# A change to a kernel

A Trainium2 kernel in raw Bass. Each change is traced through the code before it is run; then its result is given, and at the end why.

## The inputs

The reference program's inputs, by name, type and shape:

~~~text
x: float32 [64, 64, 128]
ctx_1024: float32 [64, 64, 128]
L0_attn_w_qkv: float32 [384, 128]
L0_attn_w_out: float32 [128, 128]
L0_xattn_q_w: float32 [128, 128]
L0_xattn_q_b: float32 [128]
L0_xattn_k_w: float32 [128, 128]
L0_xattn_k_b: float32 [128]
L0_xattn_v_w: float32 [128, 128]
L0_xattn_v_b: float32 [128]
L0_xattn_o_w: float32 [128, 128]
L0_xattn_o_b: float32 [128]
L0_ffn_router_w: float32 [128, 8]
L0_ffn_w1: float32 [8, 128, 128]
L0_ffn_w2: float32 [8, 128, 128]
L0_ffn_shared_gate_up: float32 [128, 256]
L0_ffn_shared_down: float32 [128, 128]
L0_ffn_shared_gate_w: float32 [128, 1]
~~~

## The kernel

This version passes the check below. Parts that the changes do not touch are left out, as marked.

~~~python
from contextlib import ExitStack
import numpy as np
import concourse.bass as bass
from concourse import mybir
ALU = mybir.AluOpType
ACT = mybir.ActivationFunctionType
F32 = mybir.dt.float32
F16 = mybir.dt.float16
BF16 = mybir.dt.bfloat16
AX_X = mybir.AxisListType.X
P = 128
D = 128
H, DH, S = 16, 8, 64
TOKENS = 64 * S
TILES = 4
G = TILES * P
NG = TOKENS // G
E = 8
PAIRS = H // 2
BANKS = 8
MASKED = -1.0e30
EPS = 1e-5
SCALE = float(DH) ** -0.5
INV_SCALE = 64.0
W_QA, W_KA, W_VA, W_QB, W_QBR, W_KB, W_KBR, W_VB = range(8)
W_1 = 8
W_GATE, W_UP = W_1 + E, W_1 + E + 1
W_2 = W_UP + 1
W_DOWN = W_2 + E
W_OA = W_DOWN + 1
W_OB = W_OA + 4
NW = W_OB + 4
ROUTER = 16
ROWS, BLOCKS = 16 * 3, 16 * 12
STACK = ROWS + BLOCKS
N_LOADS = 8
ZERO_FILLS = 5
def decoder_layer(nc, x, x_t, ctx_t, weights, router, row_consts, biases, c_ident, c_masks,
                  c_den_ones, c_spread, c_own_head, out):
    ctx = ExitStack()
    with ctx:
        def sb(name, shape, dt=F32):
            return ctx.enter_context(nc.sbuf_tensor(name, shape, dt))
        def sem(name):
            return ctx.enter_context(nc.semaphore(name))
        w = sb("w", [P, NW, D])
        rw = sb("rw", [P, E + 1])
        rows3 = sb("rows3", [P, 3, D])
        bias = sb("bias", [P, 4])
        ident = sb("ident", [P, P])
        masks = sb("masks", [P, 4, S], BF16)
        den_ones = sb("den_ones", [P, 8, 32])
        spread = sb("spread", [P, 8, P], F16)
        own_head = sb("own_head", [P, P])
        half_neg = sb("half_neg", [P, TILES])
        warm = sb("warm", [P, 1])
        seg = sb("seg", [P, TILES, E])
        xt = sb("xt", [P, G])
        ct = sb("ct", [P, G])
        xn = sb("xn", [P, TILES, D])
        split = {n: sb("split_" + n, [P, 2, G], F16) for n in ("qA", "kA", "qB", "kB")}
        q_rows = {a: sb("q_rows" + a, [P, 4, G], F16) for a in "AB"}
        k_rows = {a: sb("k_rows" + a, [P, 4, G], F16) for a in "AB"}
        q_block = {a: sb("q_block" + a, [P, 4, 4, G], F16) for a in "AB"}
        k_block = {a: sb("k_block" + a, [P, 4, 4, G], F16) for a in "AB"}
        v_block = {a: sb("v_block" + a, [P, TILES, PAIRS, 32]) for a in "AB"}
        neg_max = {a: sb("neg_max" + a, [P, TILES, H]) for a in "AB"}
        neg_max_t = {a: sb("neg_max_t" + a, [H, G], F16) for a in "AB"}
        probs = sb("probs", [P, 2, H * S])
        ctx_raw = sb("ctx_raw", [P, TILES, 256])
        inv_den = sb("inv_den", [P, P])
        inv_own = sb("inv_own", [P, P])
        inv_hi, inv_lo = sb("inv_hi", [P, P], F16), sb("inv_lo", [P, P], F16)
        ctx_n = sb("ctx_n", [P, TILES, 2, 2, S])
        ctx_s = sb("ctx_s", [P, TILES, 2, S])
        roped = sb("roped", [P, 2, G])
        rope_sum = sb("rope_sum", [P, G])
        res = sb("res", [P, TILES, D])
        stats = sb("stats", [P, TILES, 6])
        mean_var = sb("mean_var", [P, TILES, 2])
        rstd = sb("rstd", [P, TILES])
        veps = sb("veps", [P, TILES])
        eps = sb("eps", [P, TILES])
        x1 = sb("x1", [P, TILES, D])
        x1b = sb("x1b", [P, TILES, D])
        x1t = sb("x1t", [P, G])
        x2 = sb("x2", [P, TILES, D])
        x2t = sb("x2t", [P, G])
        x3 = sb("x3", [P, TILES, D])
        logit = sb("logit", [P, TILES, E + 1])
        top = sb("top", [P, TILES, 8])
        small = [sb(f"small{k}", [P, TILES, E]) for k in range(6)]
        col = [sb(f"col{k}", [P, TILES]) for k in range(4)]
        gate = sb("gate", [P, TILES, E + 1])
        act_h = sb("act_h", [P, 2, G])
        sh_h = sb("sh_h", [P, G])
        moe_sum = sb("moe_sum", [P, TILES, D])
        bank = [ctx.enter_context(nc.psum_tensor(f"bank{i}", [P, 512], F32)) for i in range(BANKS)]
        scratch = {a: nc.dram_tensor("split_" + a, [4, P, G], F16).ap() for a in "AB"}
        score_bank, t_bank = bank[0:2], bank[2:4]
        ctx_bank, y_bank, den_bank, side_bank = bank[4], bank[5], bank[6], bank[7]
        expert_bank = bank[4:6]
        def per_attention(name):
            return {a: sem(name + a) for a in "AB"}
        loaded, pool_const = sem("weights_loaded"), sem("pool_const")
        zeroed = per_attention("zeroed")
# ... lines 107 to 122 left out
        inv_step, inv_ready = per_attention("inv_step"), per_attention("inv_ready")
        spread_written, ctx_n_ready = per_attention("spread_written"), per_attention("ctx_n_ready")
        ctx_s_ready = per_attention("ctx_s_ready")
        y_written, x_turned, xt_ready = (per_attention("y_written"), per_attention("x_turned"),
                                         per_attention("xt_ready"))
        norms = "ABC"
        res_ready, rstd_ready, normed = ({a: sem(name + a) for a in norms}
                                         for name in ("res_ready", "rstd_ready", "normed"))
        stats_ready, var_ready = ({a: sem(name + a) for a in norms} for name in ("stats_ready", "var_ready"))
        veps_ready = {a: sem("veps_ready" + a) for a in norms}
        biased = sem("biased")
        logits_written, logit_ready, exp_ready = sem("logits_written"), sem("logit_ready"), sem("exp_ready")
        router_step, gates_ready = sem("router_step"), sem("gates_ready")
        h_written, silu_ready = sem("h_written"), sem("silu_ready")
        up_written, sh_ready = sem("up_written"), sem("sh_ready")
        x3_free = sem("x3_free")
        expert_written, expert_added = sem("expert_written"), sem("expert_added")
        block = ctx.enter_context(nc.Block())
        def steps(step, eng):
            step(0, a=True, b=False, c=False, nxt=True)
            step(1, a=True, b=True, c=False, nxt=True)
            with eng.Fori(2, NG - 1) as n:
                step(n, a=True, b=True, c=True, nxt=True)
            step(NG - 1, a=True, b=True, c=True, nxt=False)
            step(NG, a=False, b=True, c=True, nxt=False)
            step(NG + 1, a=False, b=False, c=True, nxt=False)
        @block.sync
        def _(sp):
# ... lines 151 to 153 left out
            def other_loads():
                sp.dma_start(w[:, W_QB:W_1], weights[:, W_QB:W_1]).then_inc(loaded, 16)
                sp.dma_start(w[:, W_OA:NW], weights[:, W_OA:NW]).then_inc(loaded, 16)
                for dst, src in ((rows3, row_consts), (bias, biases), (masks, c_masks), (den_ones, c_den_ones),
                                 (spread, c_spread), (own_head, c_own_head)):
                    sp.dma_start(dst[:], src).then_inc(loaded, 16)
                sp.dma_start(ct[:], ctx_t[0]).then_inc(ct_in, 16)
                sp.dma_start(xn[:], x[0]).then_inc(xn_in, 16)
            def expert_loads():
                sp.dma_start(rw[:], router).then_inc(experts_in, 16)
                sp.dma_start(w[:, W_1:W_OA], weights[:, W_1:W_OA]).then_inc(experts_in, 16)
            def carry(n):
                if not isinstance(n, int):
                    sp.sem_inc(carried, 1)
            def stack_rows(a, part):
                base, order, rows, done = ((0, (0, 0, 1), q_rows, scores_stacked) if part == "q" else
                                           (2, (0, 1, 0), k_rows, t_stacked))
                for s, hl in enumerate(order):
                    src = scratch[a][base + hl].rearrange("(g r) t -> r g t", g=4)
                    sp.dma_start(rows[a][32 * s:32 * s + 32], src).then_inc(done[a], 16)
            def stack_blocks(a, part):
                base, order, blocks, done = ((0, (0, 0, 1), q_block, t_stacked) if part == "q" else
                                             (2, (0, 1, 0), k_block, scores_stacked))
                for s, hl in enumerate(order):
                    src = scratch[a][base + hl].rearrange("(g r) t -> r g t", g=4)
                    for r in range(4):
                        sp.dma_start(blocks[a][32 * s + 8 * r:32 * s + 8 * r + 8, :, r, :],
                                     src[8 * r:8 * r + 8]).then_inc(done[a], 16)
            def spill(a, part):
                base = 0 if part == "q" else 2
                sp.dma_start(scratch[a][base:base + 2].rearrange("s p t -> p s t"),
                             split[part + a][:]).then_inc(spilled[a], 16)
            def maxima(a):
                for r in range(4):
                    sp.dma_start(q_block[a][96 + r:97 + r, :, r, :],
                                 neg_max_t[a][4 * r:4 * r + 4]).then_inc(max_stacked[a], 16)
            def step(n, a, b, c, nxt):
# ... lines 191 to 235 left out
                if nxt:
                    sp.wait_ge(res_ready["A"], n + 1)
                    carry(n)
                    sp.dma_start(xn[:], x[n + 1]).then_inc(xn_in, 16)
# ... lines 240 to 265 left out
        def _(pool):
# ... lines 267 to 274 left out
            def rope_sum_and_lo(n, part, k):
                pool.wait_ge(roped_ready, 4 * n + 2 * k)
                pool.tensor_tensor(rope_sum[:], roped[:, 0, :], roped[:, 1, :], ALU.add)\
                    .then_inc(rope_sum_ready, 1)
                pool.wait_ge(rope_sum_ready, 2 * n + k)
                pool.wait_ge(hi_ready["B"], 2 * n + k)
                pool.tensor_tensor(split[part + "B"][:, 1, :], rope_sum[:], split[part + "B"][:, 0, :],
                                   ALU.subtract).then_inc(split_ready["B"], 1)
            def inverse_root(n, j):
                pool.wait_ge(var_ready[j], 4 * n + 4)
                pool.tensor_tensor(veps[:], mean_var[:, :, 1], eps[:], ALU.add).then_inc(veps_ready[j], 1)
                pool.wait_ge(veps_ready[j], n + 1)
                pool.tensor_tensor(rstd[:], veps[:], half_neg[:], ALU.pow).then_inc(rstd_ready[j], 1)
            def bias_residual(n):
                pool.wait_ge(normed["A"], n + 1)
                pool.tensor_tensor(x1b[:], x1[:], rows3[:, 1:2, :].to_broadcast([P, TILES, D]), ALU.add)\
                    .then_inc(biased, 1)
            def step(n, a, b, c, nxt):
                m, k = n - 1, n - 2
                if not b and not c:
                    pool.wait_ge(loaded, 16 * N_LOADS)
                if a:
                    rope_sum_and_lo(n, "k", 1)
                    inverse_root(n, "A")
                    rope_sum_and_lo(n, "q", 2)
                if b:
                    inverse_root(m, "B")
                    pool.wait_ge(res_ready["B"], m + 1)
                if a:
                    bias_residual(n)
                if c:
                    inverse_root(k, "C")
                    pool.wait_ge(normed["C"], k + 1)
                    pool.dma_start(out[k], x3[:]).then_inc(stored, 16)
                    pool.wait_ge(stored, 16 * k + 16)
                    pool.sem_inc(x3_free, 1)
# ... lines 311 to 313 left out
        def _(pe):
            def project(slot, moving):
                return pe.matmul(side_bank[:, :], w[:, slot, :], moving, start=True, stop=True)
            def project_v(slot, source):
                for t in range(TILES):
                    mm = pe.matmul(side_bank[:, t * P:(t + 1) * P], source[:, t * P:(t + 1) * P],
                                   w[:, slot, :], start=True, stop=True)
                return mm
            def turn(dst, source):
                for t in range(TILES):
                    mm = pe.transpose(dst[:, t * P:(t + 1) * P], source(t), ident[:])
                return mm
# ... lines 326 to 339 left out
            def scores(n, a, t):
                for half in range(2):
                    if t > 0:
                        pe.wait_ge(max_ready[a], 8 * n + 2 * t + half - 1)
                    half_scores(score_bank[half], t, half, a, q_rows, k_block, masks[:, 2, :])\
                        .then_inc(scores_written[a], 1)
            def turn_maxima(n, a):
                pe.wait_ge(max_ready[a], 8 * n + 8)
                for t in range(TILES):
                    mm = pe.transpose(side_bank[0:H, t * P:(t + 1) * P], neg_max[a][:, t, :], ident[:])
                mm.then_inc(max_turned[a], 1)
            def t_scores(n, a, t):
                if t == 0:
                    pe.wait_ge(max_stacked[a], 64 * n + 64)
                for half in range(2):
                    if t > 0:
                        pe.wait_ge(probs_ready[a], 8 * n + 2 * t + half - 1)
                    half_scores(t_bank[half], t, half, a, k_rows, q_block, masks[:, 3, :])\
                        .then_inc(t_written[a], 1)
            def context(n, a, t):
                for i in range(2):
                    pe.wait_ge(probs_ready[a], 8 * n + 2 * t + i + 1)
                    if t == 2 and i == 0:
                        pe.wait_ge(ctx_kept[a], 2 * n + 1)
                    pairs = range(4 * i, 4 * i + 4)
                    for p in pairs:
                        c, at = p % 4, (t % 2) * 256 + i * P
                        mo = pe.matmul(ctx_bank[32 * c:32 * c + 32, at:at + P], v_block[a][:, t, p, :],
                                       probs[:, t % 2, p * P:(p + 1) * P], start=True, stop=True,
                                       skip_group_check=True)
                    if t % 2 == 1 and i == 1:
                        mo.then_inc(ctx_written[a], 1)
                    for p in pairs:
                        c = p % 4
                        md = pe.matmul(den_bank[32 * c:32 * c + 32, 0:P], den_ones[:, 2 * t + i, :],
                                       probs[:, t % 2, p * P:(p + 1) * P], start=(t == 0 and i == 0),
                                       stop=(t == TILES - 1 and i == 1), skip_group_check=True)
                md.then_inc(probs_used[a], 1)
            def spread_sums(n, a, u):
                if u == 0:
                    pe.wait_ge(inv_ready[a], 2 * n + 2)
                else:
                    pe.wait_ge(ctx_n_ready[a], 2 * n + 1)
                for k in range(4):
                    for part in (inv_hi, inv_lo):
                        mm = pe.matmul(y_bank[:, k * P:(k + 1) * P], spread[:, 4 * u + k, :], part[:],
                                       start=(part is inv_hi), stop=(part is inv_lo))
                mm.then_inc(spread_written[a], 1)
            def out_project(n, a, slot):
                pe.wait_ge(ctx_s_ready[a], 2 * n + 2)
                for t in range(TILES):
                    for i in range(2):
                        for b in range(2):
                            mm = pe.matmul(y_bank[64 * b:64 * b + 64, t * P:(t + 1) * P],
                                           ctx_s[:, t, i, :], w[:, slot + 2 * i + b, :],
                                           start=(i == 0), stop=(i == 1), skip_group_check=True)
                mm.then_inc(y_written[a], 1)
            def expert(n, e):
                if e < E:
                    pe.wait_ge(silu_ready, (E + 1) * n + e + 1)
                    source = act_h[:, e % 2, :]
                else:
                    pe.wait_ge(sh_ready, n + 1)
                    source = sh_h[:]
                if e == 0:
                    pe.wait_ge(ctx_kept["B"], 2 * n + 2)
                elif e == 1:
                    pe.wait_ge(res_ready["B"], n + 1)
                elif e < 6:
                    pe.wait_ge(expert_added, (E + 1) * n + e - 1)
                else:
                    pe.wait_ge(expert_added, (E + 1) * n + e)
                out_bank = expert_bank[e % 2 if e < 6 else 0]
                for t in range(TILES):
                    mm = pe.matmul(out_bank[:, t * P:(t + 1) * P], source[:, t * P:(t + 1) * P],
                                   w[:, W_2 + e, :], start=True, stop=True)
                mm.then_inc(expert_written, 1)
            def hidden(n, e):
                if e >= 2:
                    pe.wait_ge(silu_ready, (E + 1) * n + e - 1)
                pe.matmul(t_bank[e % 2][:, :], w[:, W_1 + e, :], x2t[:], start=True, stop=True)\
                  .then_inc(h_written, 1)
            def up(n):
                pe.wait_ge(silu_ready, (E + 1) * n + E)
                pe.matmul(t_bank[1][:, :], w[:, W_UP, :], x2t[:], start=True, stop=True)\
                  .then_inc(up_written, 1)
            def step(n, a, b, c, nxt):
                m, k = n - 1, n - 2
                if c:
                    hidden(k, 0)
                    hidden(k, 1)
                if a and b:
                    pe.wait_ge(v_placed["A"], 2 * n + 2)
                    turn_maxima(n, "A")
                if nxt:
                    pe.wait_ge(xt_in, 16 * n + 16)
                    pe.wait_ge(max_t_ready["A"], n + 1)
                    project(W_QA, xt[:]).then_inc(q_written["A"], 1)
                if c:
                    expert(k, 0)
                    hidden(k, 2)
                if b:
                    pe.wait_ge(scores_stacked["B"], STACK * m + STACK)
                    if a:
                        pe.wait_ge(max_ready["A"], 8 * n + 8)
                    scores(m, "B", 0)
                if c:
                    expert(k, 1)
                    hidden(k, 3)
                if nxt:
                    pe.wait_ge(split_ready["A"], 2 * n + 3)
                    project(W_KA, xt[:]).then_inc(k_written["A"], 1)
                if b:
                    scores(m, "B", 1)
                if c:
                    expert(k, 2)
                    hidden(k, 4)
                if b:
                    scores(m, "B", 2)
                if c:
                    expert(k, 3)
                    hidden(k, 5)
                if b:
                    scores(m, "B", 3)
                if c:
                    expert(k, 4)
                if b:
                    if nxt:
                        pe.wait_ge(split_ready["A"], 2 * n + 4)
                    elif a:
                        pe.wait_ge(max_t_ready["A"], n + 1)
                    turn_maxima(m, "B")
                if c:
                    expert(k, 5)
                if a:
                    pe.wait_ge(t_stacked["A"], STACK * n + STACK)
                    t_scores(n, "A", 0)
                    t_scores(n, "A", 1)
                    pe.wait_ge(v_placed["A"], 2 * n + 2)
                    if c:
                        pe.wait_ge(expert_added, (E + 1) * k + 6)
                    context(n, "A", 0)
                    t_scores(n, "A", 2)
                    context(n, "A", 1)
                    t_scores(n, "A", 3)
                    if b:
                        pe.wait_ge(max_t_ready["B"], m + 1)
                    elif nxt:
                        pe.wait_ge(split_ready["A"], 2 * n + 4)
                    pe.wait_ge(ct_in, 16 * n + 16)
                    project(W_KB, ct[:]).then_inc(k_written["B"], 1)
                    context(n, "A", 2)
                if b:
                    if a:
                        pe.wait_ge(probs_ready["A"], 8 * n + 8)
                    elif c:
                        pe.wait_ge(expert_added, (E + 1) * k + 6)
                    pe.wait_ge(t_stacked["B"], STACK * m + STACK)
                    t_scores(m, "B", 0)
                if a:
                    context(n, "A", 3)
                    pe.wait_ge(roped_ready, 4 * n + 1)
                    project(W_KBR, ct[:]).then_inc(k_written["B"], 1)
                if b:
                    t_scores(m, "B", 1)
                    if a:
                        pe.wait_ge(ctx_kept["A"], 2 * n + 2)
                        pe.wait_ge(inv_step["A"], 2 * n + 1)
                    context(m, "B", 0)
                if a:
                    spread_sums(n, "A", 0)
                if b:
                    t_scores(m, "B", 2)
                    context(m, "B", 1)
                if a:
                    spread_sums(n, "A", 1)
                if b:
                    t_scores(m, "B", 3)
                    context(m, "B", 2)
                if a:
                    out_project(n, "A", W_OA)
                if b:
                    context(m, "B", 3)
                if a:
                    pe.wait_ge(roped_ready, 4 * n + 2)
                    project_v(W_VB, ct).then_inc(v_written["B"], 1)
                if c:
                    if b:
                        pe.wait_ge(probs_ready["B"], 8 * m + 8)
                    hidden(k, 6)
                    hidden(k, 7)
                if b:
                    if a:
                        pe.wait_ge(res_ready["A"], n + 1)
                    spread_sums(m, "B", 0)
                if a:
                    pe.wait_ge(normed["A"], n + 1)
                    turn(den_bank, lambda t: x1[:, t, :]).then_inc(x_turned["A"], 1)
                if c:
                    if b:
                        pe.wait_ge(ctx_kept["B"], 2 * m + 2)
                    expert(k, 6)
                if b:
                    spread_sums(m, "B", 1)
                if a:
                    pe.wait_ge(v_placed["B"], 2 * n + 2)
                    pe.wait_ge(xt_ready["A"], n + 1)
                    project(W_QB, x1t[:]).then_inc(q_written["B"], 1)
                if c:
                    hidden(k, 8)
                if nxt:
                    pe.wait_ge(scores_stacked["A"], STACK * n + 2 * STACK)
                    if b:
                        pe.wait_ge(max_ready["B"], 8 * m + 8)
                    else:
                        pe.wait_ge(max_ready["A"], 8 * n + 8)
                    scores(n + 1, "A", 0)
                if a:
                    pe.wait_ge(roped_ready, 4 * n + 3)
                    project(W_QBR, x1t[:]).then_inc(q_written["B"], 1)
                if nxt:
                    scores(n + 1, "A", 1)
                if c:
                    up(k)
                    expert(k, 7)
                if b:
                    out_project(m, "B", W_OB)
                if nxt:
                    scores(n + 1, "A", 2)
                if c:
                    expert(k, 8)
                if nxt:
                    pe.wait_ge(roped_ready, 4 * n + 4)
                    project_v(W_VA, xt).then_inc(v_written["A"], 1)
                if b:
                    pe.wait_ge(normed["B"], m + 1)
                    turn(t_bank[0], lambda t: x2[:, t, :]).then_inc(x_turned["B"], 1)
                if nxt:
                    scores(n + 1, "A", 3)
                if b:
                    if not c:
                        pe.wait_ge(experts_in, 32)
                    pe.wait_ge(xt_ready["B"], m + 1)
                    for t in range(TILES):
                        mm = pe.matmul(den_bank[:, t * (E + 1):(t + 1) * (E + 1)],
                                       x2t[:, t * P:(t + 1) * P], rw[:], start=True, stop=True)
                    mm.then_inc(logits_written, 1)
            pe.wait_ge(first_in, 48)
            project(W_QA, xt[:]).then_inc(q_written["A"], 1)
            pe.wait_ge(split_ready["A"], 1)
            project(W_KA, xt[:]).then_inc(k_written["A"], 1)
            pe.wait_ge(split_ready["A"], 2)
            project_v(W_VA, xt).then_inc(v_written["A"], 1)
            pe.wait_ge(v_placed["A"], 2)
            pe.wait_ge(zeroed["A"], ZERO_FILLS)
            pe.wait_ge(scores_stacked["A"], STACK)
            for t in range(TILES):
                scores(0, "A", t)
            turn_maxima(0, "A")
            pe.wait_ge(zeroed["B"], ZERO_FILLS)
            pe.wait_ge(loaded, 16 * N_LOADS)
            steps(step, pe)
        @block.scalar
        def _(act):
            def hi_part(part):
                act.copy(split[part + "A"][:, 0, :], side_bank[:, :]).then_inc(hi_ready["A"], 1)
            def maxima(a):
                act.copy(neg_max_t[a][:], side_bank[0:H, :]).then_inc(max_t_ready[a], 1)
            def exps(n, a, t):
                for half in range(2):
                    act.wait_ge(t_written[a], 8 * n + 2 * t + half + 1)
                    act.activation(probs[:, t % 2, half * 512:half * 512 + 512], t_bank[half][:, :],
                                   ACT.Exp, scale=SCALE).then_inc(probs_ready[a], 1)
            def keep_context(n, a, u):
                act.wait_ge(ctx_written[a], 2 * n + u + 1)
                act.copy(ctx_raw[:, 2 * u:2 * u + 2, :].rearrange("p t c -> p (t c)"), ctx_bank[:, :])\
                   .then_inc(ctx_kept[a], 1)
            def load_table(function):
                act.activation(warm[:], half_neg[:, 0:1], function).then_inc(warm_written, 1)
            def silu(n, e):
                act.wait_ge(h_written, (E + 1) * n + e + 1)
                if e >= 2:
                    act.wait_ge(expert_written, (E + 1) * n + e - 1)
                act.activation(act_h[:, e % 2, :], t_bank[e % 2][:, :], ACT.Silu).then_inc(silu_ready, 1)
            def step(n, a, b, c, nxt):
                m, k = n - 1, n - 2
                if nxt:
                    act.wait_ge(v_written["A"], n + 1)
                    if not isinstance(n, int):
                        act.sem_inc(carried_act, 1)
                    act.dma_start(xt[:], x_t[n + 1]).then_inc(xt_in, 16)
                if c:
                    silu(k, 0)
                if a:
                    act.wait_ge(max_turned["A"], n + 1)
                    maxima("A")
                if nxt:
                    act.wait_ge(spilled["A"], 32 * n + 32)
                    act.wait_ge(q_written["A"], n + 2)
                    hi_part("q")
                if c:
                    silu(k, 1)
                    silu(k, 2)
                    silu(k, 3)
                if nxt:
                    act.wait_ge(k_written["A"], n + 2)
# ... lines 646 to 650 left out
                if b:
                    act.wait_ge(max_turned["B"], m + 1)
                    maxima("B")
                if a:
                    exps(n, "A", 0)
                    exps(n, "A", 1)
                    act.wait_ge(probs_used["A"], 4 * n + 1)
                    exps(n, "A", 2)
                    keep_context(n, "A", 0)
                    act.wait_ge(probs_used["A"], 4 * n + 2)
                    exps(n, "A", 3)
                if b:
                    if a:
                        act.wait_ge(probs_used["A"], 4 * n + 3)
                    exps(m, "B", 0)
                if a:
                    keep_context(n, "A", 1)
                if b:
                    if a:
                        act.wait_ge(probs_used["A"], 4 * n + 4)
                    exps(m, "B", 1)
                if b:
                    act.wait_ge(probs_used["B"], 4 * m + 1)
                    exps(m, "B", 2)
                if a:
                    act.wait_ge(rope_sum_ready, 2 * n + 1)
                    if b:
                        act.wait_ge(spilled["B"], 32 * n)
                    act.copy(split["kB"][:, 0, :], rope_sum[:]).then_inc(hi_ready["B"], 1)
                if b:
                    if a:
                        act.wait_ge(ctx_n_ready["A"], 2 * n + 2)
                    keep_context(m, "B", 0)
                    act.wait_ge(probs_used["B"], 4 * m + 2)
                    exps(m, "B", 3)
                    if c:
                        load_table(ACT.Silu)
                    keep_context(m, "B", 1)
                if c:
                    silu(k, 6)
                    silu(k, 7)
                if a:
                    act.wait_ge(x_turned["A"], n + 1)
                    act.copy(x1t[:], den_bank[:, :]).then_inc(xt_ready["A"], 1)
                if c:
                    silu(k, 8)
                if a:
                    act.wait_ge(rope_sum_ready, 2 * n + 2)
                    act.copy(split["qB"][:, 0, :], rope_sum[:]).then_inc(hi_ready["B"], 1)
                if b:
                    act.wait_ge(x_turned["B"], m + 1)
                    act.copy(x2t[:], t_bank[0][:, :]).then_inc(xt_ready["B"], 1)
                    act.wait_ge(logit_ready, m + 1)
                    act.activation(small[0][:], small[1][:], ACT.Exp).then_inc(exp_ready, 1)
                    act.activation(col[0][:].unsqueeze(2), logit[:, :, E:E + 1], ACT.Exp, scale=-1.0)\
                       .then_inc(exp_ready, 1)
            act.wait_ge(q_written["A"], 1)
            hi_part("q")
            act.wait_ge(k_written["A"], 1)
            hi_part("k")
            steps(step, act)
        @block.vector
        def _(dve):
            def lo_part(part):
                buf = split[part + "A"]
                dve.tensor_tensor(buf[:, 1, :], side_bank[:, :], buf[:, 0, :], ALU.subtract)\
                   .then_inc(split_ready["A"], 1)
            def place_v(a):
                for b in range(2):
                    dst = v_block[a][64 * b:64 * b + 64, :, :, 16 * b:16 * b + 16]
                    src = side_bank[64 * b:64 * b + 64, :].rearrange("p (t c d) -> p t c d", t=TILES, d=16)
                    if a == "A":
                        dve.tensor_copy(dst, src).then_inc(v_placed[a], 1)
                    else:
                        bv = rows3[64 * b:64 * b + 64, 0, :].rearrange("p (c d) -> p c d", d=16)
                        for t in range(TILES):
                            ins = dve.tensor_tensor(dst[:, t], src[:, t], bv, ALU.add)
                        ins.then_inc(v_placed[a], 1)
            def rotate(s, col_b):
                dve.scalar_tensor_tensor(
                    out=roped[:, s, :].rearrange("p (b s) -> p b s", s=S),
                    in0=side_bank[:, :].rearrange("p (b s) -> p b s", s=S),
                    scalar=bias[:, col_b:col_b + 1],
                    in1=rows3[:, 2:3, S * s:S * s + S].to_broadcast([P, G // S, S]),
                    op0=ALU.add, op1=ALU.mult).then_inc(roped_ready, 1)
            def maxima(n, a, t):
                for half in range(2):
                    dve.wait_ge(scores_written[a], 8 * n + 2 * t + half + 1)
                    dve.tensor_reduce(
                        neg_max[a][:, t, :].rearrange("p (r g) -> p g r", r=4)[:, 2 * half:2 * half + 2, :],
                        score_bank[half][:, :].rearrange("p (g r k) -> p g r k", g=2, k=S),
                        AX_X, ALU.max, negate=True).then_inc(max_ready[a], 1)
            def inverse_sums(n, a):
                dve.wait_ge(probs_used[a], 4 * n + 4)
                dve.reciprocal(inv_den[:], den_bank[:, 0:P]).then_inc(inv_step[a], 1)
                dve.wait_ge(inv_step[a], 2 * n + 1)
                dve.tensor_tensor(inv_own[:], inv_den[:], own_head[:], ALU.mult).then_inc(inv_step[a], 1)
                dve.wait_ge(inv_step[a], 2 * n + 2)
                dve.tensor_copy(inv_hi[:], inv_own[:]).then_inc(inv_ready[a], 1)
                dve.wait_ge(inv_ready[a], 2 * n + 1)
                dve.tensor_tensor(inv_lo[:], inv_own[:], inv_hi[:], ALU.subtract).then_inc(inv_ready[a], 1)
            def normalise(n, a, u):
                tiles = slice(2 * u, 2 * u + 2)
                dve.wait_ge(ctx_kept[a], 2 * n + u + 1)
                dve.wait_ge(spread_written[a], 2 * n + u + 1)
                dve.tensor_tensor(ctx_n[:, tiles].rearrange("p t i r q -> p (t i r q)"), y_bank[:, :],
                                  ctx_raw[:, tiles, :].rearrange("p t c -> p (t c)"),
                                  ALU.mult).then_inc(ctx_n_ready[a], 1)
                dve.wait_ge(ctx_n_ready[a], 2 * n + u + 1)
                dve.tensor_tensor(ctx_s[:, tiles], ctx_n[:, tiles, :, 0, :], ctx_n[:, tiles, :, 1, :],
                                  ALU.add).then_inc(ctx_s_ready[a], 1)
            def statistics(n, j, source):
                for t in range(TILES):
                    dve.bn_stats(stats[:, t, :], source[:, t, :]).then_inc(stats_ready[j], 1)
                dve.wait_ge(stats_ready[j], 4 * n + 4)
                if not isinstance(n, int):
                    dve.sem_inc(carried, 1)
                for t in range(TILES):
                    dve.bn_aggr(mean_var[:, t, :], stats[:, t, :]).then_inc(var_ready[j], 1)
            def normed_rows(n, j, source, dst):
                dve.wait_ge(rstd_ready[j], n + 1)
                for t in range(TILES):
                    ins = dve.tensor_scalar(dst[:, t, :], source[:, t, :], mean_var[:, t, 0:1],
                                            rstd[:, t:t + 1], ALU.subtract, ALU.mult)
                ins.then_inc(normed[j], 1)
            def add_residual(n, j, residual):
                dve.wait_ge(y_written[j], n + 1)
                dve.tensor_tensor(res[:].rearrange("p t d -> p (t d)"), y_bank[:, :],
                                  residual[:].rearrange("p t d -> p (t d)"), ALU.add)\
                   .then_inc(res_ready[j], 1)
                dve.wait_ge(res_ready[j], n + 1)
                statistics(n, j, res)
            def bc(a):
                return a.to_broadcast([P, TILES, E])
            def router_gates(n):
                done = [0]
                def chain(ins):
                    done[0] += 1
                    ins.then_inc(router_step, 1)
                    dve.wait_ge(router_step, ROUTER * n + done[0])
                dve.wait_ge(logits_written, n + 1)
                chain(dve.tensor_copy(logit[:].rearrange("p t e -> p (t e)"),
                                      den_bank[:, 0:TILES * (E + 1)]))
                if not isinstance(n, int):
                    dve.sem_inc(carried, 1)
                for t in range(TILES):
# ... lines 797 to 800 left out
                chain(dve.tensor_tensor(small[2][:], lg, bc(second), ALU.is_gt))
                chain(dve.tensor_tensor(small[3][:], lg, bc(second), ALU.is_equal))
                chain(dve.tensor_tensor_scan(small[4][:].rearrange("p t e -> p (t e)"),
                                             seg[:].rearrange("p t e -> p (t e)"),
                                             small[3][:].rearrange("p t e -> p (t e)"), 0.0,
                                             ALU.mult, ALU.add))
                chain(dve.tensor_tensor(col[1][:].unsqueeze(2), first, second, ALU.is_gt))
                chain(dve.tensor_scalar(col[1][:], col[1][:], -1.0, 2.0, ALU.mult, ALU.add))
                chain(dve.tensor_tensor(small[4][:], small[4][:], bc(col[1][:].unsqueeze(2)), ALU.is_le))
                chain(dve.tensor_tensor(small[4][:], small[4][:], small[3][:], ALU.mult))
                chain(dve.tensor_tensor(small[4][:], small[4][:], small[2][:], ALU.add))
                dve.wait_ge(exp_ready, 2 * n + 2)
                chain(dve.tensor_reduce(col[2][:], small[0][:], AX_X, ALU.add))
                chain(dve.reciprocal(col[2][:], col[2][:]))
                chain(dve.tensor_tensor(small[4][:], small[4][:], small[0][:], ALU.mult))
                chain(dve.tensor_tensor(gate[:, :, 0:E], small[4][:], bc(col[2][:].unsqueeze(2)), ALU.mult))
                chain(dve.tensor_scalar(col[3][:], col[0][:], 1.0, None, ALU.add))
                chain(dve.reciprocal(gate[:, :, E:E + 1], col[3][:].unsqueeze(2)))
                assert done[0] == ROUTER
            def shared_hidden(n):
                dve.wait_ge(silu_ready, (E + 1) * n + E + 1)
                dve.wait_ge(up_written, n + 1)
                dve.tensor_tensor(sh_h[:], t_bank[1][:, :], act_h[:, E % 2, :], ALU.mult).then_inc(sh_ready, 1)
            def add_expert(n, e):
                if e > 0:
                    dve.wait_ge(expert_added, (E + 1) * n + e)
                dve.wait_ge(expert_written, (E + 1) * n + e + 1)
                before = x2 if e == 0 else moe_sum
                for t in range(TILES):
                    ins = dve.scalar_tensor_tensor(
                        out=moe_sum[:, t, :], in0=expert_bank[e % 2 if e < 6 else 0][:, t * P:(t + 1) * P],
                        scalar=gate[:, t, e:e + 1], in1=before[:, t, :], op0=ALU.mult, op1=ALU.add)
                ins.then_inc(expert_added, 1)
            def step(n, a, b, c, nxt):
                m, k = n - 1, n - 2
                if c:
                    add_expert(k, 0)
                if nxt:
                    dve.wait_ge(hi_ready["A"], 2 * n + 3)
                    lo_part("q")
                if b:
                    maxima(m, "B", 0)
                if c:
                    add_expert(k, 1)
                if nxt:
                    dve.wait_ge(hi_ready["A"], 2 * n + 4)
                    lo_part("k")
                if b:
                    maxima(m, "B", 1)
                if c:
                    add_expert(k, 2)
                if b:
                    maxima(m, "B", 2)
                if c:
                    add_expert(k, 3)
                if b:
                    maxima(m, "B", 3)
                if c:
                    add_expert(k, 4)
                    add_expert(k, 5)
                if a:
                    dve.wait_ge(k_written["B"], 2 * n + 1)
# ... lines 863 to 866 left out
                    normalise(n, "A", 0)
                    normalise(n, "A", 1)
                    dve.wait_ge(xn_in, 16 * n + 16)
                    add_residual(n, "A", xn)
                if b:
                    inverse_sums(m, "B")
                if a:
                    normed_rows(n, "A", res, x1)
                if b:
                    normalise(m, "B", 0)
                if a:
                    dve.wait_ge(v_written["B"], n + 1)
                    place_v("B")
                if b:
                    normalise(m, "B", 1)
                if a:
                    dve.wait_ge(rope_sum_ready, 2 * n + 1)
                    dve.wait_ge(q_written["B"], 2 * n + 1)
                    rotate(0, 0)
                if c:
                    add_expert(k, 6)
                if nxt:
                    maxima(n + 1, "A", 0)
                if a:
                    dve.wait_ge(q_written["B"], 2 * n + 2)
                    rotate(1, 1)
                if nxt:
                    maxima(n + 1, "A", 1)
                if c:
                    shared_hidden(k)
                    add_expert(k, 7)
                if b:
                    dve.wait_ge(biased, m + 1)
                    add_residual(m, "B", x1b)
                if c:
                    add_expert(k, 8)
                if b:
                    normed_rows(m, "B", res, x2)
                if nxt:
                    maxima(n + 1, "A", 2)
                    dve.wait_ge(v_written["A"], n + 2)
                    place_v("A")
                    maxima(n + 1, "A", 3)
                if b:
                    router_gates(m)
                if c:
                    dve.wait_ge(expert_added, (E + 1) * k + E + 1)
                    dve.wait_ge(x3_free, k + 1)
                    statistics(k, "C", moe_sum)
                if c:
                    normed_rows(k, "C", moe_sum, x3)
                    dve.wait_ge(normed["C"], k + 1)
            def zero_fills(a):
                dve.memset(q_rows[a][96:128], 0.0).then_inc(zeroed[a], 1)
                dve.memset(k_rows[a][96:128], 1.0).then_inc(zeroed[a], 1)
                dve.memset(v_block[a][:], 0.0).then_inc(zeroed[a], 1)
            dve.memset(k_block["A"][:], 0.0).then_inc(zeroed["A"], 1)
            dve.wait_ge(hi_ready["A"], 1)
            lo_part("q")
            dve.wait_ge(hi_ready["A"], 2)
            lo_part("k")
            zero_fills("A")
            dve.wait_ge(zeroed["A"], ZERO_FILLS)
            dve.wait_ge(v_written["A"], 1)
            place_v("A")
            dve.memset(k_block["B"][:], 0.0).then_inc(zeroed["B"], 1)
            zero_fills("B")
            dve.wait_ge(pool_const, 4)
            for t in range(TILES):
                maxima(0, "A", t)
            dve.wait_ge(loaded, 16 * N_LOADS)
            steps(step, dve)
def constants():
# ... lines 940 to 943 left out
    rope = np.concatenate([np.tile(np.concatenate([cos, cos]), (H, 1)),
                           np.tile(np.concatenate([-sin, sin]), (H, 1))], axis=1)
# ... lines 946 to 964 left out
def kernel(**inputs):
# ... lines 966 to 970 left out
    def swap_halves(m):
        return m.reshape(H, 2, DH // 2, -1)[:, ::-1].reshape(D, -1)
    def out_slices(m):
        rows = m.T.reshape(2, 4, 2, DH, D)
        slots = np.zeros((2, 2, 4, 2, 2, DH, D), m.dtype)
        for b in range(2):
            slots[:, b, :, b] = rows
        return slots.reshape(4, P, D)
# ... lines 979 to 995 left out
    aps = {k: nc.dram_tensor("in_" + k, v.shape, mybir.dt.from_np(v.dtype), kind="ExternalInput").ap()
           for k, v in arrays.items()}
    out = nc.dram_tensor("out", (NG, P, TILES, D), F32, kind="ExternalOutput").ap()
# ... lines 999 to 1003 left out
~~~

## The check

Each version is built for the chip and then run in the instruction-level simulator with its race detector on. The run must end, and the outputs must be finite and agree with the reference within bounds. A version can fail by a data race, a semaphore race, a deadlock, NaN or inf, wrong values, a read of memory that it has not written, or a refusal by the build. The simulator fills memory that was never written with NaN and refuses most reads of bytes that still belong to an earlier tile.

## Change 1, to the kernel above

~~~diff
--- before.py
+++ after.py
@@ -67,7 +67,7 @@
         neg_max = {a: sb("neg_max" + a, [P, TILES, H]) for a in "AB"}
         neg_max_t = {a: sb("neg_max_t" + a, [H, G], F16) for a in "AB"}
         probs = sb("probs", [P, 2, H * S])
-        ctx_raw = sb("ctx_raw", [P, TILES, 256])
+        ctx_raw = {a: sb("ctx_raw" + a, [P, TILES, 256]) for a in "AB"}
         inv_den = sb("inv_den", [P, P])
         inv_own = sb("inv_own", [P, P])
         inv_hi, inv_lo = sb("inv_hi", [P, P], F16), sb("inv_lo", [P, P], F16)
@@ -407,9 +407,9 @@
                     pe.wait_ge(res_ready["B"], n + 1)
                 elif e < 6:
                     pe.wait_ge(expert_added, (E + 1) * n + e - 1)
-                else:
+                elif e < 8:
                     pe.wait_ge(expert_added, (E + 1) * n + e)
-                out_bank = expert_bank[e % 2 if e < 6 else 0]
+                out_bank = expert_bank[e % 2 if e < 7 else e - 7]
                 for t in range(TILES):
                     mm = pe.matmul(out_bank[:, t * P:(t + 1) * P], source[:, t * P:(t + 1) * P],
                                    w[:, W_2 + e, :], start=True, stop=True)
@@ -469,15 +469,17 @@
                     elif a:
                         pe.wait_ge(max_t_ready["A"], n + 1)
                     turn_maxima(m, "B")
-                if c:
+                if c and not a:
                     expert(k, 5)
                 if a:
                     pe.wait_ge(t_stacked["A"], STACK * n + STACK)
                     t_scores(n, "A", 0)
+                    if c:
+                        expert(k, 5)
                     t_scores(n, "A", 1)
                     pe.wait_ge(v_placed["A"], 2 * n + 2)
                     if c:
-                        pe.wait_ge(expert_added, (E + 1) * k + 6)
+                        pe.wait_ge(expert_added, (E + 1) * k + 5)
                     context(n, "A", 0)
                     t_scores(n, "A", 2)
                     context(n, "A", 1)
@@ -507,6 +509,8 @@
                         pe.wait_ge(inv_step["A"], 2 * n + 1)
                     context(m, "B", 0)
                 if a:
+                    if c:
+                        pe.wait_ge(expert_added, (E + 1) * k + 6)
                     spread_sums(n, "A", 0)
                 if b:
                     t_scores(m, "B", 2)
@@ -561,12 +565,15 @@
                     scores(n + 1, "A", 1)
                 if c:
                     up(k)
+                if b:
+                    out_project(m, "B", W_OB)
+                if c:
                     expert(k, 7)
-                if b:
-                    out_project(m, "B", W_OB)
                 if nxt:
                     scores(n + 1, "A", 2)
                 if c:
+                    if b:
+                        pe.wait_ge(res_ready["B"], m + 1)
                     expert(k, 8)
                 if nxt:
                     pe.wait_ge(roped_ready, 4 * n + 4)
@@ -584,6 +591,8 @@
                         mm = pe.matmul(den_bank[:, t * (E + 1):(t + 1) * (E + 1)],
                                        x2t[:, t * P:(t + 1) * P], rw[:], start=True, stop=True)
                     mm.then_inc(logits_written, 1)
+                if c:
+                    pe.wait_ge(expert_added, (E + 1) * k + E + 1)
             pe.wait_ge(first_in, 48)
             project(W_QA, xt[:]).then_inc(q_written["A"], 1)
             pe.wait_ge(split_ready["A"], 1)
@@ -612,7 +621,7 @@
                                    ACT.Exp, scale=SCALE).then_inc(probs_ready[a], 1)
             def keep_context(n, a, u):
                 act.wait_ge(ctx_written[a], 2 * n + u + 1)
-                act.copy(ctx_raw[:, 2 * u:2 * u + 2, :].rearrange("p t c -> p (t c)"), ctx_bank[:, :])\
+                act.copy(ctx_raw[a][:, 2 * u:2 * u + 2, :].rearrange("p t c -> p (t c)"), ctx_bank[:, :])\
                    .then_inc(ctx_kept[a], 1)
             def load_table(function):
                 act.activation(warm[:], half_neg[:, 0:1], function).then_inc(warm_written, 1)
@@ -678,8 +687,6 @@
                         act.wait_ge(spilled["B"], 32 * n)
                     act.copy(split["kB"][:, 0, :], rope_sum[:]).then_inc(hi_ready["B"], 1)
                 if b:
-                    if a:
-                        act.wait_ge(ctx_n_ready["A"], 2 * n + 2)
                     keep_context(m, "B", 0)
                     act.wait_ge(probs_used["B"], 4 * m + 2)
                     exps(m, "B", 3)
@@ -754,7 +761,7 @@
                 dve.wait_ge(ctx_kept[a], 2 * n + u + 1)
                 dve.wait_ge(spread_written[a], 2 * n + u + 1)
                 dve.tensor_tensor(ctx_n[:, tiles].rearrange("p t i r q -> p (t i r q)"), y_bank[:, :],
-                                  ctx_raw[:, tiles, :].rearrange("p t c -> p (t c)"),
+                                  ctx_raw[a][:, tiles, :].rearrange("p t c -> p (t c)"),
                                   ALU.mult).then_inc(ctx_n_ready[a], 1)
                 dve.wait_ge(ctx_n_ready[a], 2 * n + u + 1)
                 dve.tensor_tensor(ctx_s[:, tiles], ctx_n[:, tiles, :, 0, :], ctx_n[:, tiles, :, 1, :],
@@ -828,7 +835,7 @@
                 before = x2 if e == 0 else moe_sum
                 for t in range(TILES):
                     ins = dve.scalar_tensor_tensor(
-                        out=moe_sum[:, t, :], in0=expert_bank[e % 2 if e < 6 else 0][:, t * P:(t + 1) * P],
+                        out=moe_sum[:, t, :], in0=expert_bank[e % 2 if e < 7 else e - 7][:, t * P:(t + 1) * P],
                         scalar=gate[:, t, e:e + 1], in1=before[:, t, :], op0=ALU.mult, op1=ALU.add)
                 ins.then_inc(expert_added, 1)
             def step(n, a, b, c, nxt):
@@ -894,14 +901,15 @@
                     maxima(n + 1, "A", 1)
                 if c:
                     shared_hidden(k)
-                    add_expert(k, 7)
                 if b:
                     dve.wait_ge(biased, m + 1)
                     add_residual(m, "B", x1b)
                 if c:
+                    add_expert(k, 7)
+                if b:
+                    normed_rows(m, "B", res, x2)
+                if c:
                     add_expert(k, 8)
-                if b:
-                    normed_rows(m, "B", res, x2)
                 if nxt:
                     maxima(n + 1, "A", 2)
                     dve.wait_ge(v_written["A"], n + 2)
~~~

### Trace

1. The hunks, in order.
 - `ctx_raw` becomes two SBUF tensors, A and B: 4 x 256 x 4 = 4096 more bytes per partition.
 - `expert`: the added-wait at `(E + 1) * n + e` now covers e = 6 and 7 only; banks are e % 2 for e < 7, then index 0 (bank 4) for e = 7 and index 1 (bank 5, `y_bank`) for e = 8.
 - PE `step`: with `a`, `expert(k, 5)` moves behind `t_scores(n, "A", 0)`; the wait before `context(n, "A", 0)` drops from +6 to +5.
 - PE: a wait for +6 is added before `spread_sums(n, "A", 0)`.
 - PE: `out_project(m, "B")` goes ahead of `expert(k, 7)`; `expert(k, 8)` gets a wait on `res_ready["B"]`.
 - PE: the step ends with a wait on `expert_added`.
 - ACT: `keep_context` writes `ctx_raw[a]`; the wait on `ctx_n_ready["A"]` goes.
 - DVE: `normalise` reads `ctx_raw[a]`; `add_expert` takes the new banks; `add_expert(k, 7)` follows `add_residual(m, "B", x1b)`, and `normed_rows(m, "B", ...)` stands between experts 7 and 8.

2. `ctx_raw`. ACT writes `ctx_raw[a]` under `ctx_kept[a]`; DVE waits `ctx_kept[a], 2 * n + u + 1` before reading the same name. The removed wait kept B's copy from overwriting A's data, which now has its own tensor. Can B's next copy overwrite data that `normalise(m, "B", 1)` still reads? `keep_context(m+1, "B", 0)` needs `ctx_written["B"]` from PE contexts behind `out_project(m, "B")`, which waited `ctx_s_ready[a], 2 * n + 2`. DVE raised that after both reads. The same chain serves A. Closed. The largest tensors are four blocks of 16 KiB and 17.5 KiB of weights; the growth is small.

3. Bank 4 at the end of the step. Expert 6 uses bank 4, then expert 7 uses bank 4 after `pe.wait_ge(expert_added, (E + 1) * n + e)` with e = 7: count 9k+7, so expert 6 has been added. Closed by that wait.

4. Bank 5 for expert 8. In a step with b, `out_project(m, "B")` writes it and `add_residual` reads it. PE waits `res_ready["B"], m + 1` before expert 8, and that increment is on the read itself. At n = 9 (NG = 8, NG + 1), b is false; the last user is expert 5, and expert 6 had waited for 9k+6. DVE reads index e - 7 = 1, which agrees with PE. Closed.

5. Who reuses banks 4 and 5 in the next step? `expert(k, 0)` waits `ctx_kept["B"]` and `expert(k, 1)` waits `res_ready["B"]`; neither covers `add_expert(k, 8)`. The new tail wait `expert_added, (E + 1) * k + E + 1` covers both 7 and 8. For k = 0 that is 9, nine increments. Does it deadlock? DVE reaches `add_expert(k, 8)` through `normed_rows(m, "B")`, which needs Pool's `inverse_root(m, "B")`, fed by `add_residual`. That needs `y_written["B"]`, issued by PE before expert 7. Router work comes later on DVE and is already fed. No cycle.

6. Order of experts 7 and 8 on both sides. PE: up, out_project B, expert 7, scores(A,2), wait res_ready B, expert 8. DVE: shared_hidden, add_residual B, add 7, normed_rows B, add 8, maxima(A,2). `scores(n+1, "A", 2)` waits at most 8n+12, which maxima(A,1) supplies before `shared_hidden`. Closed.

7. The weaker wait before `context(n, "A", 0)`. It writes `ctx_bank` (bank 4) and `den_bank`. Experts 0, 2 and 4 use bank 4; +5 means experts 0 to 4 have been added. Expert 5 in bank 5 may still be read by DVE; the next writer of bank 5 is `spread_sums(n, "A", 0)`, where +6 is now awaited. Closed by that added wait.

8. The moved `expert(k, 5)`. Its bank 5 was last used by expert 3; e = 5 waits `expert_added` at 9k+4, so expert 3 has been added. Its own data are safe. But the call also carried `pe.wait_ge(silu_ready, (E + 1) * n + e + 1)`, that is 9k+6. Was anything behind it depending on that wait?
 `hidden(k, 5)` writes `t_bank[5 % 2]` = `t_bank[1]` (bank 3). ACT's `silu(k, 5)` reads `t_bank[1]` and then raises silu_ready to 9k+6. `t_scores(n, "A", 0)` writes `t_bank[half]`, bank 3 for half 1. With t = 0 the `probs_ready` wait is skipped, as `if t > 0` shows.

9. Trace the first step with a and c, n = 2, k = 0, m = 1. PE: `hidden(0, 5)` into bank 3; `scores(1, "B", 3)`; `expert(0, 4)` waits silu_ready 5, so silu 4 has finished with bank 2; then `split_ready["A"]` at 8 and `turn_maxima(1, "B")` with `max_ready["B"]` at 16. Next `t_stacked["A"]` and `max_stacked["A"]` at 192. Then half 0 into bank 2, covered by expert 4, and half 1 into bank 3. Only afterwards comes `expert(0, 5)` with silu_ready 6.

10. Could one of the other waits imply silu 5?
 - `max_ready["B"]` 16 is from DVE's `maxima(m, "B", 3)`, behind `add_expert(k, 3)`; that chain reaches silu 3.
 - `split_ready["A"]` 8 is from `lo_part("k")`, after ACT's `hi_part("k")`. The ACT lines 646 to 650 that hold the end of this part are left out; `hi_part("k")` directly follows the printed `k_written` wait in kind. At n = NG - 1 = 7, where nxt is false, this wait is replaced by `max_t_ready["A"], n + 1`, raised by ACT's `maxima("A")` before silu 1.
 - `max_stacked["A"]` follows SP's copies of `neg_max_t["A"]`, again from ACT's `maxima("A")`, before silu 1. SP's step order is in left-out lines; no printed line makes these copies wait for ACT work behind silu 5.
 - `t_stacked["A"]` carries q_block and k_rows of group n, split and spilled in the previous step (ACT waits `spilled["A"], 32 * n + 32` before overwriting).
 None of the printed waits reaches silu 5. Expert 4 gives only silu 4.

11. Does queue order help? `hidden(k, 5)` precedes half 1 on PE, but the reader is on ACT, an independent engine. The Trainium skill's page on PSUM says that a TensorE write and a ScalarE read in one bank and quadrant are not arbitrated, and must be guarded by semaphore per bank. So the half-1 matmuls may write bank 3 while `silu(k, 5)` reads it, or before it reads. In the earlier order silu_ready 9k+6 stood ahead of `t_scores(n, "A", 0)` and ordered the pair. At step NG the order is unchanged, since `if c and not a` keeps expert 5 first.

12. Weighing. The bank changes, the tail wait and the split `ctx_raw` all close. The moved expert 5 took the only printed guard for `silu(k, 5)`'s read of bank 3 with it, from n = 2 through n = 7. The forecast is a data race on `t_bank[1]` between the half-1 `t_scores(n, "A", 0)` matmul and the Silu read. Wrong values would be a later symptom. The remaining doubt is the hidden order of SP's step, which could in principle supply an edge.

Verdict before the run: it fails with a data race (chance of passing: 9 in 100).

### Result

The version failed with a data race.

~~~text
PsumBankConflict: PSUM bank conflict (core 0): PE WRITE(bank3) and the earlier Activation READ(bank3) both use PSUM bank 3, partitions 0-31, and nothing orders them: the earlier instruction is Activation instruction #60 and engine PE is only synchronized with Activation instructions through #59.
Prior Instruction I-3055 : ACT Activation wait:S[expert_written]>=R[Activation_tmp_3039] out=[dt.float32@act_h_set+512:[[1024, 128], [1, 512]]] in=[dt.float32@bank3_set:[[512, 128], [1, 512]], 0, 1, 0] func=ActivationFunctionType.Silu  update:S[silu_ready]++1
Current Instruction I-1564 :  PE Matmult out=[dt.float32@bank3_set:[[512, 64], [1, 256]]] in=[dt.float16@q_blockA_set+4096:[[8192, 128], [512, 4], [1, 64]], dt.float16@k_rowsA_set+1024:[[2048, 128], [1, 64]]] start_tensor_calc=True stop_tensor_calc=True tile_size=(128, 64) tile_position=(0, 0) 
~~~

## Trying a fix

Steps 8 to 11 found this fault. PE's Matmult is half 1 of `t_scores(n, "A", 0)`, writing bank 3 (`t_bank[1]`). ACT instruction #60 is the `Silu` of `silu(k, 5)`, reading it. PE is ordered only through #59; it needs `silu_ready` at 9k+6 before that half.

~~~diff
--- before.py
+++ after.py
@@ -474,4 +474,6 @@
                 if a:
                     pe.wait_ge(t_stacked["A"], STACK * n + STACK)
+                    if c:
+                        pe.wait_ge(silu_ready, (E + 1) * k + 6)
                     t_scores(n, "A", 0)
                     if c:
~~~

`silu(k, 5)` raises `silu_ready` to 9k+6 after its read of bank 3, so both halves now come behind it, while `expert(k, 5)` stays at its new place. A deadlock is unlikely: the version before the change waited for the same count ahead of these matmuls, and the silu needs only `hidden(k, 5)` and `expert(k, 3)`, issued earlier. No memory is added. The remaining risk is a second race in the later bank changes that this one hid. Chance of passing: 90 in 100.

The patched version passed the check.

The run confirms that the added wait orders the pair and that no second fault shows in the check; the patched version was not run on a chip. It cures the fault, but half 0 writes bank 2 and now also waits for silu 5, an overlap that a wait between the halves would keep. "the silu needs only `hidden(k, 5)` and `expert(k, 3)`" holds for its own semaphore waits; ACT's earlier queued work must come first too. The call of `silu(k, 5)` stands in left-out lines; the message identifies it by bank 3, the output at `act_h` + 512 (odd e) and the fact that PE is already ordered behind silu 4.

## Why change 1 failed

The PSUM page of the Trainium skill states the deciding rule: a TensorE write and a ScalarE read in one bank and quadrant are not arbitrated and need a semaphore. Before the change, the `silu_ready` wait inside `expert(k, 5)` stood ahead of `t_scores(n, "A", 0)` and supplied it. The change moved that wait behind both halves, so a chip could raise `PSUM_COLLISION` or give Silu wrong data (not run).

The trace in hindsight. The forecast was right. Steps 8 to 10 decided it, and they hold.

Step 10 rested partly on left-out lines: it guessed the end of `hi_part("k")` and could not see SP's `step`. The result settles that no hidden edge orders the pair in the reported step.

To carry over. When a call is moved past another on the same queue, list the waits inside it and check which buffers of the overtaken call they also guarded, here the PSUM bank whose Silu read only that wait ordered.
